# A change to a kernel

A Trainium2 kernel in raw Bass. Each change is traced through the code before it is run; then its result is given, and at the end why.

## The inputs

From the reference program:

~~~python
kernel_name = 'mk_recurrent_d2_jaxref_r8_048c99'
~~~

The reference program's inputs, by name, type and shape:

~~~text
L0_attn_x: float32 [8, 256, 256]
L0_attn_Wq: float32 [256, 256]
L0_attn_bq: float32 [256]
L0_attn_Wk: float32 [256, 256]
L0_attn_bk: float32 [256]
L0_attn_Wv: float32 [256, 256]
L0_attn_bv: float32 [256]
L0_attn_Wo: float32 [256, 256]
L0_attn_bo: float32 [256]
L0_ffn_router_weight: float32 [8, 256]
L0_ffn_gate_up_proj: float32 [8, 352, 256]
L0_ffn_down_proj: float32 [8, 256, 176]
L0_ffn_sh_gate_w: float32 [704, 256]
L0_ffn_sh_up_w: float32 [704, 256]
L0_ffn_sh_down_w: float32 [256, 704]
L0_ffn_shared_gate_w: float32 [1, 256]
L1_attn_w_qkv: float32 [256, 768]
L1_attn_b_qkv: float32 [768]
L1_attn_w_proj: float32 [256, 256]
L1_attn_b_proj: float32 [256]
L1_ffn_gate_w: float32 [16, 256]
L1_ffn_w1: bfloat16 [16, 176, 256]
L1_ffn_w2: bfloat16 [16, 256, 176]
L1_ffn_w3: bfloat16 [16, 176, 256]
L1_ffn_sw1: bfloat16 [352, 256]
L1_ffn_sw2: bfloat16 [256, 352]
L1_ffn_sw3: bfloat16 [352, 256]
~~~

## The kernel

This version passes the check below. Parts that the changes do not touch are left out, as marked.

~~~python
from contextlib import ExitStack
import concourse.bass as bass
from concourse import mybir
F32 = mybir.dt.float32
F32R = mybir.dt.float32r
BF16 = mybir.dt.bfloat16
F16 = mybir.dt.float16
U32 = mybir.dt.uint32
ALU = mybir.AluOpType
ACT = mybir.ActivationFunctionType
AX = mybir.AxisListType
ds = bass.ds
P = 128
D = 256
KT = D // P
SEQ = 256
CH = 512
TPC = CH // P
H, HD = 16, 16
# ... lines 20 to 24 left out
WCOLS = 2 * KT * P + D
C_ID = 0
# ... lines 27 to 29 left out
C_IOTA = C_BD + P
# ... lines 31 to 34 left out
COUNT_BANK = (6, 3)
MAX_BANK, PROJECT_BANK, TAIL_BANK = 7, (3, 6), 3
# ... lines 37 to 41 left out
SLOPE_ROW, MAX_ROW, ALL_ROWS = 96, 99, 101
INNER = 176
EXPERTS = (E0, E1)
ROWS = (E0 * INNER, E1 * INNER)
FULL = (ROWS[0] // P, ROWS[1] // P)
SHARED = (6, 3)
SLOTS = (2 * 2048 // P + E0 - 1, 2 * 2048 // P + E1 - 1)
PIECES = 6
XRING = 6
YRING = 4
# ... lines 52 to 57 stand in the diff
def after(n):
    return n + 1
def tile(L, n):
    return n + L * SLOTS[0]
def item(L, n):
# ... lines 63 to 69 left out
def once(L, n):
    return n + L
# ... lines 72 to 85 left out
def n_tiles(rows):
    return -(-rows // P)
def two_block_kernel(nc, x_in, cf_in, cb_in, a0_in, c0_in, r0_in, w0_in, a1_in, c1_in, r1_in, w1_in, spread_in, out):
# ... lines 89 to 97 left out
    slots_dram = nc.dram_tensor("slots", (SLOTS[0] * P, D), F32, kind="Internal").ap()
# ... lines 99 to 102 left out
    slots1_dram = nc.dram_tensor("slots1", (SLOTS[1] * P, ROW), F32, kind="Internal").ap()
    returned_dram = nc.dram_tensor("results_by_token", (2 * NTOK * P + SLOTS[1] * P, D), F32, kind="Internal").ap()
    with ExitStack() as ctx:
# ... lines 106 to 113 left out
        PS = [ctx.enter_context(nc.psum_tensor(f"bank{b}", [P, 512], F32)) for b in range(8)]
# ... lines 115 to 130 left out
        ident = cf[:, C_ID:C_ID + P]
# ... lines 132 to 168 left out
        dnh0 = tb("dnh0", [P, E0, 2, D], F32R)
        dnl0 = tb("dnl0", [P, E0, 2, D], F32R)
# ... lines 171 to 188 left out
        hth0 = tb("hth0", [P, 2, D], F32R)
        htl0 = tb("htl0", [P, 2, D], F32R)
# ... lines 191 to 213 left out
        rest = [tb("rest_0", [P, CH], F32)]
# ... lines 215 to 217 left out
        QS, KS = {}, {}
# ... lines 219 to 231 left out
        rest.append(tb("rest_1", [P, CH], F32))
# ... lines 233 to 235 left out
        by_head = rest[1][:, 0:P]
# ... lines 237 to 239 left out
        hth1 = tb("hth1", [P, 2, D], F32R)
        htl1 = tb("htl1", [P, 2, D], F32R)
        ys1 = tb("ys1", [P, YRING, D], F32)
        dn1 = [tb("dn1_first", [P, E1, D], F32R)]
        dn_stage = tb("dn_stage", [P, 4, 4, 2 * D], BF16)
        dn1.append(tb("dn1_second", [P, E1, D], F32R))
# ... lines 246 to 251 left out
        gs1 = tb("gs1", [P, 2, INNER], F32)
# ... lines 253 to 261 left out
        gs, hs = (gs0, gs1), (hs0, hs1)
        hth, htl, ys, rets = (hth0, hth1), (htl0, htl1), (ys0, ys1), (rets0, rets1)
        class Routing:
            def __init__(self, e, flat, lg, owners):
                n = NTOK * e
                rows = lambda a: a.rearrange("p (t e) -> p t e", e=e)
                self.ex, self.pr, self.place = (rows(flat[:, k * n:(k + 1) * n]) for k in range(3))
                self.hot = flat[:, 3 * n:5 * n].rearrange("p (r t e) -> p r t e", r=2, e=e)
                self.chosen = rows(flat[:, 5 * n:6 * n].bitcast(BF16)[:, 0:n])
                self.lg = rows(lg)
# ... lines 272 to 303 left out
        et_ps, et_hi, et_lo = sem("expert_hT_ps"), sem("expert_hT_hi"), sem("expert_hT_lo")
        ey_ps, ey_sb = sem("expert_y_ps"), sem("expert_y_sb")
        pads_set = sem("h_pads_set")
# ... lines 307 to 312 left out
        w_landed = [sem(f"weight_piece_landed_{n}") for n in range(2)]
# ... lines 314 to 321 left out
        s_stage = sem("down_stage_landed")
        dn_zero, dn_act, dn_dve, sd_set = sem("down_zeroed"), sem("down_act"), sem("down_dve"), sem("shared_down_set")
# ... lines 324 to 340 left out
        block = ctx.enter_context(nc.Block())
        def piece(n):
            at = (n % 2) * (NTOK // 2) * D
            if n < 2 * KT:
                k, g = n // 2, n % 2
# ... lines 346 to 354 stand in the diff
            kind, half_ = j % 2, j % 4 // 2
            return parts[:, kind, 2 - which if kind else which, :, half_, :]
        def rest_of(j):
            return rest[1 if j < 4 else j % 2]
        def by_sequence(a):
            return a.rearrange("p (b n) -> p b n", b=2)
        @block.sync
        def _(sp):
# ... lines 363 to 373 left out
            slope_rows = slice(SLOPE_ROW, MAX_ROW)
# ... lines 375 to 382 left out
            sp.dma_start(slots_dram.rearrange("(n p) d -> p n d", p=P),
                         zrow[:, 0:D].unsqueeze(1).to_broadcast([P, SLOTS[0], D])).then_inc(s_zeroed, 16)
            w0_rows = w0_in.rearrange("n p c -> (n p) c")[0:ROWS[0], :].rearrange("(e i) c -> i e c", i=INNER)
            def load_slots(L, j):
                ring, rows = ((xg0, slots_dram), (xg1, slots1_dram))[L]
                sp.dma_start(ring[:, j % XRING, :], rows[j * P:(j + 1) * P, :]).then_inc(xg_landed[j % XRING], 16)
# ... lines 389 to 392 left out
            def load_piece(n):
                dst = [p_[0] for p_ in piece(n)]
                if n < 2 * KT:
                    k, g = n // 2, n % 2
                    sp.dma_start(dst[0].rearrange("p (n r) -> p n r", r=P),
                                 w0_in[0:FULL[0], :, (g * KT + k) * P:(g * KT + k + 1) * P].rearrange("n p r -> p n r"))\
                      .then_inc(w_landed[n % 2], 16)
# ... lines 400 to 406 stand in the diff
                    sp.wait_ge(w_lo, n - 1)
                load_piece(n)
            sp.dma_start(cb[:], cb_in[:, 0:MASKS]).then_inc(s_a1, 16)
            sp.dma_start(a1[:], a1_in).then_inc(s_a1, 16)
            sp.dma_start(c1[:], c1_in).then_inc(s_a1, 16)
# ... lines 412 to 417 left out
            sp.dma_start(stage[:, 0:(SHARED[0] - 1) * WCOLS].rearrange("p (n c) -> p n c", c=WCOLS),
# ... lines 419 to 449 left out
            def store_parts(i, kind):
                sp.wait_ge(part_low, after(4 * i + kind + 3))
                for copies, which in ((slice(kind ^ 1, 3 + (kind ^ 1)), slice(0, 3)),
                                      (slice(3 * kind, 3 * kind + 1), slice(2 * kind, 2 * kind + 1))):
# ... lines 454 to 456 left out
            def load_sequence(bb):
# ... lines 458 to 464 left out
                for kind, dst in enumerate((QS, KS)):
                    for u in range(2):
                        first = 1 - u if kind else u
                        sp.dma_start(dst[slot][3 * HD * u:3 * HD * (u + 1)].rearrange("p h n -> p (h n)"),
                                     parts_dram[i, kind, first:first + 3, b].rearrange("t d h n -> d t (h n)"))\
# ... lines 470 to 499 left out
                    sp.dma_start(gu1[:, k, g, :].rearrange("p (n r) -> p n r", r=P),
                                 w1_in[0:FULL[1], :, (g * KT + k) * P:(g * KT + k + 1) * P].rearrange("n p r -> p n r"))\
                      .then_inc(s_gu, 16)
            w1_rows = w1_in.rearrange("n p c -> (n p) c")[0:ROWS[1], :].rearrange("(e i) c -> i e c", i=INNER)
            sp.wait_ge(st_ps, after(12 * (NSEQ - 2)))
# ... lines 505 to 512 stand in the diff
                sp.wait_ge(returned[n], 16 * len(range(n, SLOTS[1], YRING)))
            for c in range(NCH):
                for r in range(2):
                    row = r * NTOK * P + c * CH
                    sp.dma_start(rets1[:, TPC * c:TPC * c + TPC, r, :],
# ... lines 518 to 525 left out
        def _(pool):
# ... lines 527 to 547 left out
            def scatter_halves(together):
                pool.wait_ge(halves_low, NCH)
                pool.wait_ge(s_zeroed1, 16)
                for n in range(2 * NTOK):
                    r, t = n // NTOK, n % NTOK
                    if n % NTOK == 0:
                        if r:
                            pool.wait_ge(scattered[1], 16 * NTOK)
                            pool.tensor_tensor(rows1[:, :, 0], own_places[:, NTOK:], slotf[:, NTOK:], ALU.subtract)
# ... lines 557 to 563 left out
            def low_halves(c):
                tiles = slice(TPC * c, TPC * c + TPC)
                pool.wait_ge(halves_high, c + 1)
                pool.tensor_tensor(rows_low[:, tiles, :], xn[:, tiles, :], rows_high[:, tiles, :], ALU.subtract)\
                    .then_inc(halves_low, 1)
            def reciprocal_deviation(c):
                tiles = slice(TPC * c, TPC * c + TPC)
# ... lines 571 to 591 left out
            pool.memset(dnh0.bitcast(F32)[:, :, 1, :], 0.0).then_inc(s_zero, 1)
            pool.memset(dnl0.bitcast(F32)[:, :, 1, :], 0.0).then_inc(s_zero, 1)
# ... lines 594 to 597 left out
            pool.memset(hs0[:, :, INNER:D], 0.0).then_inc(pads_set, 1)
            pool.wait_ge(pads_set, 1)
# ... lines 600 to 605 left out
            for a in range(2):
                ins = pool.tensor_copy(slope_row[SLOPE_ROW:MAX_ROW].rearrange("p (t r a) n -> p a t r n", r=2, a=2)[:, a],
                                       slopes[SLOPE_ROW:MAX_ROW, 5, :].rearrange("p (r a t) -> p a t r", r=2, a=2)[:, a]
                                       .unsqueeze(3).to_broadcast([3, H // 4, 2, 64]))
            ins.then_inc(rows_set, 1)
# ... lines 611 to 621 left out
            pool.tensor_copy(ident16[:], ident).then_inc(ones_set, 1)
# ... lines 623 to 628 left out
            for j in range(4, POOL_PARTS):
# ... lines 630 to 634 left out
                pool.tensor_tensor(part_of(j, 2), by_sequence(rest_of(j)), part_of(j, 1), ALU.subtract)\
# ... lines 636 to 640 left out
            pool.wait_ge(ex_set, once(1, 1))
# ... lines 642 to 648 left out
            pool.memset(dn1[1].bitcast(F32), 0.0).then_inc(dn_zero, 1)
            for kind in range(2):
                pool.wait_ge(part_stored[kind], 32 * NCH)
            pool.memset(hs1[:, :, INNER:D], 0.0).then_inc(pads_set, 1)
# ... lines 653 to 659 left out
        def _(pe):
# ... lines 661 to 697 left out
            def router(L, c):
# ... lines 699 to 702 left out
                bank = PS[1 if L == 0 else 6 if c < 2 else TAIL_BANK]
# ... lines 704 to 711 left out
            def counts(L):
                e, chosen, bank = EXPERTS[L], routes[L].chosen, PS[COUNT_BANK[L]]
                pe.wait_ge(chosen_set, once(L, 1))
# ... lines 715 to 776 left out
            def attended_transposes(i):
                for b in range(2):
                    pe.wait_ge(an_ready, 2 * i + b + 1)
                    for t in range(2):
                        for m in range(2):
                            mm = pe.transpose(PS[4 + b][:, m * SEQ + t * P:m * SEQ + (t + 1) * P],
                                              an[:, 2 * b + t, m * P:(m + 1) * P], ident)
# ... lines 784 to 800 left out
            def shared_gates(L, k):
# ... lines 802 to 811 left out
                for out_, col, ready in ((g, 0, sg_ps), (u, KT * P, su_ps)):
                    if L == 0:
                        terms = [(swh[n], xx, kt) for kt in range(KT) for xx in (xh0[c % 2], xl0[c % 2])]
                        terms += [(swl[n], xh0[c % 2], kt) for kt in range(KT)]
                    else:
                        terms = [(shared_w[:, n, :], xx[:, c % 2], kt) for kt in range(KT) for xx in (xh16, xl16)]
                    for at, (w, xx, kt) in enumerate(terms):
                        mm = pe.matmul(out_[:], w[:, col + kt * P:col + (kt + 1) * P], xx[:, kt, :],
                                       start=(at == 0), stop=(at == len(terms) - 1))
                    mm.then_inc(ready, 1)
            def y_bank(L, c, t):
                return PS[4 + 2 * (L * c % 2) + t // 2][:, (t % 2) * D:(t % 2 + 1) * D]
            def down_weights(L, n):
                return (swh[n][:, 2 * KT * P:WCOLS], swl[n][:, 2 * KT * P:WCOLS]) if L == 0 else (shared_d[:, n, :],)
            def shared_down_high(L, k):
# ... lines 827 to 832 left out
                for t in range(TPC):
                    for at, w in enumerate(down_weights(L, n)):
                        pe.matmul(y_bank(L, c, t), hh[L][:, k % 2, t * P:(t + 1) * P], w,
                                  start=(n == 0 and t % 2 == 0 and at == 0), stop=False, skip_group_check=True)
            def add_second_results(c):
                pe.wait_ge(back_landed[c], 32)
                for t in range(TPC):
                    pe.matmul(y_bank(1, c, t), ident, rets1[:, TPC * c + t, 1, :], start=False, stop=False,
# ... lines 841 to 850 left out
            def shared(L, chunks, between, begun=False, amid=None):
# ... lines 852 to 855 left out
                for k in items:
# ... lines 857 to 860 left out
                    if waiting is not None:
# ... lines 862 to 868 left out
            def rows_in(L, j):
# ... lines 870 to 872 left out
                if L:
                    bank, halves = PS[j % 2][:].bitcast(F16), xg1[:, j % XRING, 2:ROW].bitcast(F16)
                    for k in range(2 * KT):
                        mm = pe.transpose(bank[:, k * P:(k + 1) * P], halves[:, k * P:(k + 1) * P], ident16[:])
                else:
                    for k in range(KT):
                        mm = pe.transpose(PS[j % 2][:, k * P:(k + 1) * P], xg0[:, j % XRING, k * P:(k + 1) * P], ident)
                mm.then_inc(xg_ps, 1)
            def expert_gates(L, j, expert):
# ... lines 882 to 888 left out
                out_ = PS[2 + j % 2][:, 0:2 * INNER].rearrange("p (g i) -> p g i", g=2)
                if L == 0:
                    terms = [(a[:, j % 2, k * P:(k + 1) * P], w, k)
                             for a, w in ((xgh0, guh0), (xgl0, guh0), (xgh0, gul0)) for k in range(KT)]
                else:
                    terms = [(xgT1[:, j % 2, k * P:(k + 1) * P], gu1, k % KT) for k in range(2 * KT)]
                for n, (a, w, k) in enumerate(terms):
                    mm = pe.matmul(out_, a, w[:, k, :, ds(expert * INNER, INNER)],
                                   start=(n == 0), stop=(n == len(terms) - 1))
                mm.then_inc(eg_ps, 1)
            def expert_hT(L, j):
                if j >= 2:
                    pe.wait_ge(et_lo, tile(L, j - 1))
                if j == 0:
                    pe.wait_ge(pads_set, once(L, 1))
# ... lines 904 to 912 stand in the diff
                if L == 0 and j == 0:
                    pe.wait_ge(s_sb[0], 2 * NCH)
                    pe.wait_ge(w_lo, PIECES)
                if L and j == 0:
# ... lines 917 to 934 stand in the diff
                expert = {}
                for n in range(SLOTS[L] + 3):
                    if n < SLOTS[L]:
                        if n % TOGETHER == 0:
                            group = range(n, min(n + TOGETHER, SLOTS[L]))
                            loaded = nc.values_load_multi_w_load_instructions(
                                expert_of[0:1, group.start:group.stop], engines=[mybir.EngineType.PE],
                                min_val=0, max_val=EXPERTS[L] - 1,
                                skip_runtime_bounds_check_because="own_tiles clamps every entry to the last expert, and counts are not negative")
                            expert.update(zip(group, loaded[1]))
                        rows_in(L, n)
                    if 0 <= n - 1 < SLOTS[L]:
                        expert_gates(L, n - 1, expert[n - 1])
                    if 0 <= n - 2 < SLOTS[L]:
                        expert_hT(L, n - 2)
                    if 0 <= n - 3:
                        expert_down(L, n - 3, expert.pop(n - 3))
# ... lines 952 to 976 left out
            def project(j, bank):
                i, kind, half_ = j // 4, j % 2, j % 4 // 2
                for k in range(KT):
                    w0_ = kind * 512 + k * D + half_ * P
                    mm = pe.matmul(PS[bank][:], a1[:, w0_:w0_ + P], xt[:, k, i * CH:(i + 1) * CH],
# ... lines 982 to 990 left out
            def scores(bb, p):
                g, part = p // 3, p % 3
                bank, q, k = PS[6 + p % 2], QS[bb % 3][0:MAX_ROW], KS[bb % 3][0:MAX_ROW]
                if p == 0:
                    pe.wait_ge(qk_landed[bb % 3], 16 * (4 * (bb // 3 + 1) + 2))
                    j = projected(bb - 2) if bb else None
                    if j is not None:
# ... lines 998 to 1010 left out
                for n in range(heads):
                    h = column(4 * g + 2 * (part % 2) + n)
                    pe.matmul(bank[:, n * keys:(n + 1) * keys], q[:, h, qt * P:(qt + 1) * P], k[:, h, 0:keys],
                              start=(n == 0), stop=False, skip_group_check=True)
                pe.matmul(bank[:].rearrange("p (n k) -> p n k", n=heads)[:, :, qt * P:(qt + 1) * P], identb,
                          mask_q.unsqueeze(1).to_broadcast([P, heads, P]), start=False, stop=True,
                          skip_group_check=True).then_inc(sm_ps, 1)
            def max_transposes(bb, sides):
                pe.wait_ge(sm_read, after(12 * bb + 6 * sides.stop))
                for side in sides:
                    for qt in range(2):
                        mm = pe.transpose(PS[MAX_BANK][0:H // 2, side * SEQ + qt * P:side * SEQ + (qt + 1) * P],
                                          mneg[:, qt, side:H:2], ident)
                mm.then_inc(mt_ps, len(sides))
            def scores_T(bb, g):
# ... lines 1026 to 1030 left out
                for part in range(3):
                    bank = PS[part]
                    heads, queries_, kt = (2, SEQ, 0) if part < 2 else (4, P, 1)
                    pe.wait_ge(exd, after(max(12 * bb + 3 * g + part - 2, 0)))
                    for n in range(heads):
                        h = column(4 * g + 2 * (part % 2) + n)
                        pe.matmul(bank[:, n * queries_:(n + 1) * queries_], k[:, h, kt * P:(kt + 1) * P],
                                  q[:, h, kt * P:SEQ], start=(n == 0), stop=False, skip_group_check=True)
                    pe.matmul(bank[:].rearrange("p (n q) -> p n q", n=heads)[:, :, 0:P], identb,
                              mask_k.unsqueeze(1).to_broadcast([P, heads, P]), start=False, stop=True,
# ... lines 1041 to 1122 left out
            def attention(u):
# ... lines 1124 to 1130 left out
                if done:
# ... lines 1132 to 1134 left out
                    if u == 2:
                        counts(1)
                        pe.wait_ge(counts_read, once(1, 1))
# ... lines 1138 to 1223 left out
        def _(act):
# ... lines 1225 to 1238 left out
            def weight_high(n):
                act.wait_ge(w_landed[n % 2], piece_landed(n))
                if n >= 2 * KT:
                    act.wait_ge(s_zero, 3)
                for raw_, high, _ in piece(n):
                    ins = act.activation(high, raw_, ACT.Copy)
                ins.then_inc(w_hi, 1)
# ... lines 1246 to 1293 left out
            def shared_result(L, c):
                act.wait_ge(s_down, item(L, SHARED[L] * (c + 1)))
                for b in range(2):
                    bank, t0 = PS[4 + 2 * (L * c % 2) + b], TPC * c + 2 * b
                    if L:
                        ins = act.activation(xn[:, t0:t0 + 2, :], bank[:].rearrange("p (t d) -> p t d", t=2), ACT.Copy)
                    else:
                        for t in range(2):
                            ins = act.activation(xn[:, t0 + t, :], bank[:, t * D:(t + 1) * D], ACT.Identity,
                                                 scale=sgate[:, t0 + t, :])
                    ins.then_inc(s_res, 1)
# ... lines 1305 to 1324 left out
            def experts(L, between):
# ... lines 1326 to 1330 left out
                def silu(j):
# ... lines 1332 to 1334 left out
                    act.activation(gs[L][:, j % 2, :], PS[2 + j % 2][:, 0:INNER], ACT.Silu).then_inc(eg_silu, 1)
                def hT_high(j):
                    act.wait_ge(et_ps, tile(L, j + 1))
                    if j >= 2:
                        act.wait_ge(ey_ps, tile(L, j - 1))
                    act.activation(hth[L][:, j % 2, :], PS[4 + j % 2][:, 0:D], ACT.Copy).then_inc(et_hi, 1)
# ... lines 1341 to 1382 left out
            def chunk_before(k):
                c, n = k // SHARED[0], k % SHARED[0]
                if k == 4:
                    act.wait_ge(s_zrow, 1)
                    act.dma_start(slots1_dram.rearrange("(n p) d -> p n d", p=P),
                                  zrow[:].unsqueeze(1).to_broadcast([P, SLOTS[1], ROW])).then_inc(s_zeroed1, 16)
# ... lines 1389 to 1420 left out
            def exp_scores(bb, g):
                for part in range(3):
                    act.wait_ge(st_ps, after(12 * bb + 3 * g + part + 1))
                    act.wait_ge(pv_ps, after(max(4 * bb + g - 1, 0)))
                    dst = exps0[:, g % 2, 2 * part:2 * part + 2, :] if part < 2 else exps1[:, g % 2, :, :]
                    act.activation(dst, PS[part][:].rearrange("p (n q) -> p n q", n=2 if part < 2 else 4), ACT.Exp,
# ... lines 1427 to 1454 left out
            def high_halves(c):
                tiles = slice(TPC * c, TPC * c + TPC)
# ... lines 1457 to 1459 left out
            def shared_down_weights():
                act.wait_ge(s_sw, 16)
                act.activation(shared_d[:], shared_w[:, :, 2 * KT * P:WCOLS], ACT.Copy).then_inc(sd_set, 1)
            def attention(u):
# ... lines 1464 to 1490 left out
                if ahead and j is not None:
                    values_copy(u + 1)
                sums_copy(u, 1)
                if ahead:
                    place_maxima(u + 1, SECOND)
                    if j is None:
# ... lines 1497 to 1521 left out
            def down_high(k):
                act.wait_ge(s_h, item(1, k + 1))
                if k >= 2:
                    act.wait_ge(s_down, item(1, k - 1))
                act.activation(hh1[:, k % 2, :], hf1[:, k % 2, :], ACT.Copy).then_inc(s_hh, 1)
            def first_down_weights(n):
# ... lines 1528 to 1534 stand in the diff
            down_high(0)
            silu(1)
            down_high(1)
            silu(2)
            down_high(2)
# ... lines 1540 to 1544 left out
            def chunk_gates(k):
                if k == 6:
                    high_x(1, 3)
                for n, after_item in enumerate((6, 7, 9, 10, 11)):
# ... lines 1549 to 1555 left out
        def _(dve):
            prime(dve, [s_sb[1], part_rest, part_low, sm_read, mt_high, mt_sb, ao_ready, div_vec])
            class Steps:
                def __init__(self, sem_, base):
                    self.sem, self.base, self.n = sem_, base, 0
                def __call__(self, ins):
                    self.n += 1
                    ins.then_inc(self.sem, 1)
                    dve.wait_ge(self.sem, after(self.base + self.n))
            def result(L, bb, bank, row):
                dve.wait_ge(s_ps[L], after(bb + 1) if L else bb + 1)
                dve.tensor_tensor(s_[:, 2 * bb:2 * bb + 2, :], PS[bank][:].rearrange("p (t d) -> p t d", t=2),
                                  row.unsqueeze(1).to_broadcast([P, 2, D]), ALU.add).then_inc(s_sb[L], 1)
            def sums(L, c, step):
# ... lines 1570 to 1573 left out
                for t in range(TPC * c, TPC * c + TPC):
                    ins = dve.bn_stats(stats[:, t, :], x[:, t, :])
                step(ins)
                for t in range(TPC * c, TPC * c + TPC):
                    ins = dve.bn_aggr(mv[:, t, :], stats[:, t, :])
                ins.then_inc(s_mv, 1)
            def normalise(L, c, step):
                tiles = slice(TPC * c, TPC * c + TPC)
# ... lines 1582 to 1586 left out
                for t in range(TPC * c, TPC * c + TPC):
                    dve.tensor_scalar(xn[:, t, :], x[:, t, :], mv[:, t, 0:1], rs[:, t:t + 1],
                                      ALU.subtract, ALU.mult).then_inc(s_xn, 1)
            def probabilities(step):
                R = routes[0]
# ... lines 1592 to 1594 left out
                dve.tensor_tensor(R.lg, lg, top0.to_broadcast([P, NTOK, E0]), ALU.subtract).then_inc(lsub_set, 1)
# ... lines 1596 to 1598 left out
                step(dve.tensor_tensor(R.pr, R.ex, topsum[:].to_broadcast([P, NTOK, E0]), ALU.mult))
                step(dve.tensor_scalar(sgate[:], sgate[:], 1.0, None, ALU.add))
                step(dve.reciprocal(sgate[:], sgate[:]))
            def sigmoids(step):
                R = routes[1]
                dve.wait_ge(ex_set, once(1, 1))
                step(dve.tensor_scalar(R.ex, R.ex, 1.0, None, ALU.add))
                step(dve.reciprocal(R.pr, R.ex))
            def best_values(L, step):
                R = routes[L]
                for t in range(NTOK):
                    ins = dve.max(topk[:, t, :], R.pr[:, t, :])
                step(ins)
            def best_experts(L, tiles, step):
                R = routes[L]
                for t in tiles:
                    ins = dve.max_index(topki[:, t, :], topk[:, t, :], R.pr[:, t, :])
                step(ins)
            def mark_chosen(L, step):
                R, e = routes[L], EXPERTS[L]
                step(dve.tensor_copy(topkf[:], topki[:, :, 0:2]))
                for r in range(2):
                    ins = dve.tensor_tensor(R.hot[:, r], cf[:, C_IOTA:C_IOTA + e].unsqueeze(1).to_broadcast([P, NTOK, e]),
                                            topkf[:, :, r:r + 1].to_broadcast([P, NTOK, e]), ALU.is_equal)
                step(ins)
                dve.tensor_tensor(R.chosen, R.hot[:, 0], R.hot[:, 1], ALU.add).then_inc(chosen_set, 1)
            def shares(step):
                step(dve.tensor_tensor(topsum[:], topk[:, :, 0:1], topk[:, :, 1:2], ALU.add))
                step(dve.reciprocal(topsum[:], topsum[:]))
                step(dve.tensor_tensor(share[:], topk[:, :, 0:2], topsum[:].to_broadcast([P, NTOK, 2]), ALU.mult))
            def label_rows():
# ... lines 1630 to 1632 left out
                dve.tensor_tensor(rows1[:, :, 0], own_places[:, 0:NTOK], slotf[:, 0:NTOK], ALU.subtract)
                dve.tensor_copy(rows1[:, :, 1], share[:, :, 0]).then_inc(labels_set, 1)
            def first_rows(L, step):
                R, e = routes[L], EXPERTS[L]
                dve.wait_ge(count_ps, once(L, 1))
# ... lines 1638 to 1641 left out
                step(dve.tensor_scalar(count, counted[:, NTOK * e:(NTOK + 1) * e], 1.0 / P, (P - 1.0) / (2 * P),
                                       ALU.mult, ALU.add))
                step(dve.tensor_scalar(tiles, count, ROUND, ROUND, ALU.add, ALU.subtract))
                step(dve.tensor_tensor_scan(end, onesf[:, 0:e], tiles, 0.0, ALU.mult, ALU.add))
                step(dve.tensor_tensor(base, end, tiles, ALU.subtract))
                dve.scalar_tensor_tensor(out=R.place, in0=base.unsqueeze(1).to_broadcast([P, NTOK, e]), scalar=float(P),
                                         in1=ranks, op0=ALU.mult, op1=ALU.add).then_inc(counts_read, 1)
                dve.wait_ge(counts_read, once(L, 1))
            def place_rows(L, step):
                R = routes[L]
                for r in range(2):
                    ins = dve.tensor_tensor(R.hot[:, r], R.hot[:, r], R.place, ALU.mult)
                step(ins)
                step(dve.tensor_reduce(slotf[:], R.hot.rearrange("p r t e -> p (r t) e"), AX.X, ALU.add))
                dve.tensor_copy(slot_of[:], slotf[:]).then_inc(slots_set, 1)
            def own_tiles(L, step):
                R, e, slots, end = routes[L], EXPERTS[L], SLOTS[L], tot[:, 2, 0:EXPERTS[L]]
                step(dve.tensor_tensor(R.owners, counting[:, 0:slots + 1].unsqueeze(2).to_broadcast([1, slots + 1, e]),
                                       end[0:1, :].unsqueeze(1).to_broadcast([1, slots + 1, e]), ALU.is_ge))
# ... lines 1661 to 1663 left out
            def weight_low(n):
                dve.wait_ge(w_hi, n + 1)
                for raw_, high, low in piece(n):
                    ins = dve.tensor_tensor(low, raw_, high.bitcast(F32), ALU.subtract)
                ins.then_inc(w_lo, 1)
            def decay_queries(i):
                for m in range(2):
                    dve.wait_ge(qr_sb, 2 * i + m + 1)
                    qq = qT[:, i % 2, m, :].rearrange("p (b n) -> p b n", b=2)
                    dve.tensor_tensor(qq, qq, cf[:, C_DROW:C_DROW + SEQ].unsqueeze(1).to_broadcast([P, 2, SEQ]),
                                      ALU.mult).then_inc(qT_ready, 1)
            def add_biases(i, t):
                if i:
                    dve.wait_ge(kvm_ps, 2 * i)
                bank = kv_bank(i, t)
                dve.wait_ge(kv_ps, TPC * i + t + 1)
                dve.tensor_tensor(kn[:, t, :], PS[bank][:, 0:D], r0[:, 0:D], ALU.add)
                dve.tensor_tensor(vo[:, t, :, 0:P], PS[bank + 1][:, 0:D].rearrange("p (m n) -> p m n", m=2),
                                  r0[:, D:2 * D].rearrange("p (m n) -> p m n", m=2), ALU.add).then_inc(kv_sb, 1)
            def linear_attention(i, step):
# ... lines 1684 to 1686 left out
                for b in range(2):
                    dve.wait_ge(kvm_ps, 2 * i + b + 1)
                    src = PS[b][:].rearrange("p (m n) -> p m n", m=2)
                    dve.tensor_tensor(kvm[:, b, :, 0:P], src[:, :, 0:P],
                                      cf[:, C_BD:C_BD + P].unsqueeze(1).to_broadcast([P, 2, P]), ALU.mult)
                    dve.tensor_tensor(kvm[:, b, :, P:VO], src[:, :, P:VO],
                                      cf[:, C_BD:C_BD + P:HD].unsqueeze(1).to_broadcast([P, 2, H // 2]),
                                      ALU.mult).then_inc(kvm_ready, 1)
# ... lines 1695 to 1698 left out
                for b in range(2):
                    dve.wait_ge(nd_ps, 2 * i + b + 1)
                    for t in (2 * b, 2 * b + 1):
                        ins = dve.tensor_scalar(den[:, t, :, 0].rearrange("p (m n) -> p m n", m=2),
                                                PS[4 + t][:].rearrange("p (m n) -> p m n", m=2)[:, :, P:VO],
                                                EPS_Z, None, ALU.add)
                    step(ins)
                    step(dve.reciprocal(rden[:, 2 * b:2 * b + 2], den[:, 2 * b:2 * b + 2]))
                    for t in (2 * b, 2 * b + 1):
                        ins = dve.tensor_tensor(an[:, t, :].rearrange("p (m h e) -> p m h e", m=2, e=HD),
# ... lines 1709 to 1711 left out
                                                .to_broadcast([P, 2, H // 2, HD]), ALU.mult)
                    ins.then_inc(an_ready, 1)
# ... lines 1714 to 1727 left out
            def shared_weight_low(n):
                dve.wait_ge(sw_hi, n + 1)
                dve.tensor_tensor(swl[n], raw[n], swh[n].bitcast(F32), ALU.subtract).then_inc(sw_lo, 1)
            def low_x(L, c):
                dve.wait_ge(xs_hi, chunk(L, c + 1))
                high, low = (xh16[:, c % 2], xl16[:, c % 2]) if L else (xh0[c % 2].bitcast(F32), xl0[c % 2])
                dve.tensor_tensor(low, xt[:, :, c * CH:(c + 1) * CH], high, ALU.subtract).then_inc(xs_lo, 1)
            def shared(L, chunks, between, amid=None):
                items = [SHARED[L] * c + n for c in chunks for n in range(SHARED[L])]
                hhf = hh[L].bitcast(F32)
                def product(k):
# ... lines 1739 to 1742 left out
                    dve.tensor_tensor(hf[L][:, k % 2, :], PS[2 * (k % 2) + 1][:], sg[L][:, k % 2, :], ALU.mult)\
                       .then_inc(s_h, 1)
                def low_part(k):
# ... lines 1746 to 1748 left out
                    dve.tensor_tensor(hl[L][:, k % 2, :], hf[L][:, k % 2, :], hhf[:, k % 2, :], ALU.subtract)\
# ... lines 1750 to 1760 left out
            def experts(L, between):
                def rows_low(j):
# ... lines 1763 to 1765 left out
                    dve.tensor_tensor(xgl0[:, j % 2, :], PS[j % 2][:, 0:D], xgh0.bitcast(F32)[:, j % 2, :], ALU.subtract)\
# ... lines 1767 to 1772 left out
                def slot_label(j):
                    place, part = xg1[:, j % XRING, 0:1], xg1[:, j % XRING, 1:2]
                    dve.tensor_tensor(returns_to[:, j:j + 1], place, unused_places[:, j:j + 1], ALU.add)
                    dve.tensor_copy(slot_share[:, j:j + 1], part).then_inc(slot_labelled, 1)
                def product(j):
                    dve.wait_ge(eg_silu, tile(L, j + 1))
                    if j >= 2:
                        dve.wait_ge(et_ps, tile(L, j - 1))
                    dve.tensor_tensor(hs[L][:, j % 2, 0:INNER], PS[2 + j % 2][:, INNER:2 * INNER], gs[L][:, j % 2, :],
                                      ALU.mult).then_inc(eh_set, 1)
                def hT_low(j):
# ... lines 1784 to 1790 stand in the diff
                        if L:
                            rows_copy(n)
                        else:
                            rows_low(n)
                    if 0 <= n - 1 < SLOTS[L]:
                        product(n - 1)
# ... lines 1797 to 1801 left out
            def combine(t):
# ... lines 1803 to 1805 left out
                dve.scalar_tensor_tensor(out=xn[:, t, :], in0=rets0[:, t % RETS, 0, :], scalar=share[:, t, 0:1],
                                         in1=xn[:, t, :], op0=ALU.mult, op1=ALU.add).then_inc(first_added, 1)
                dve.wait_ge(first_added, t + 1)
                dve.scalar_tensor_tensor(out=xn[:, t, :], in0=rets0[:, t % RETS, 1, :], scalar=share[:, t, 1:2],
                                         in1=xn[:, t, :], op0=ALU.mult, op1=ALU.add).then_inc(combined, 1)
            def add_returned(n):
                c, tiles = n // 2, slice(2 * n, 2 * n + 2)
# ... lines 1813 to 1823 left out
            def update_x(L, n):
                tiles = slice(2 * n, 2 * n + 2)
                dve.wait_ge(gate_set, half(L, n + 1))
                dve.tensor_tensor(xn[:, tiles, :], xn[:, tiles, :], s_[:, tiles, :], ALU.mult).then_inc(gated, 1)
# ... lines 1828 to 1843 left out
            def rest_part(j, bank):
# ... lines 1845 to 1847 left out
                dve.scalar_tensor_tensor(out=by_sequence(rest_of(j)), in0=by_sequence(PS[bank][:]),
                                         scalar=c1_heads[:, bias:bias + 1], in1=part_of(j, 0),
                                         op0=ALU.add, op1=ALU.subtract).then_inc(part_rest, 1)
            def low_part(j):
                dve.wait_ge(part_mid, after(j + 1))
                dve.tensor_tensor(part_of(j, 2), by_sequence(rest_of(j)), part_of(j, 1), ALU.subtract)\
                   .then_inc(part_low, 1)
            def maxima(bb, p):
                heads, h0, qt = (2, 4 * (p // 3) + 2 * (p % 3), 1) if p % 3 < 2 else (4, 4 * (p // 3), 0)
                dve.wait_ge(sm_ps, after(12 * bb + p + 1))
                first = column(h0)
                dve.tensor_reduce(mneg[:, qt, first:first + 2 * heads - 1:2], PS[6 + p % 2][:].rearrange("p (n k) -> p n k", n=heads),
                                  AX.X, ALU.max, negate=True).then_inc(sm_read, 1)
            def read_max(bb, sides):
                src = PS[MAX_BANK][0:H // 2, sides.start * SEQ:sides.stop * SEQ].rearrange("p (s n) -> p s n", n=SEQ)
                high, low = (mT[r:r + H // 2, sides.start:sides.stop, :] for r in (0, 32))
# ... lines 1864 to 1866 left out
                dve.tensor_copy(high, src).then_inc(mt_high, len(sides))
                dve.wait_ge(mt_high, after(2 * bb + sides.stop))
                dve.tensor_tensor(low, src, high, ALU.subtract).then_inc(mt_sb, len(sides))
# ... lines 1870 to 1909 left out
            def slope_parts_set(step):
                rows = slice(SLOPE_ROW, MAX_ROW)
                hi, lo, total, left, last, placed = (slopes[rows, n, :] for n in range(6))
                first, second = (slope_parts[rows, n, :] for n in range(2))
                own_row = [cf[rows, C_ID + SLOPE_ROW + n:C_ID + SLOPE_ROW + n + 1] for n in range(3)]
                step(dve.tensor_tensor(total, hi, lo, ALU.add))
                step(dve.tensor_copy(first, total))
                step(dve.tensor_tensor(left, total, first, ALU.subtract))
                step(dve.tensor_copy(second, left))
                step(dve.tensor_tensor(last, left, second, ALU.subtract))
                step(dve.tensor_scalar(placed, total, own_row[0], None, ALU.mult))
                step(dve.scalar_tensor_tensor(out=placed, in0=left, scalar=own_row[1], in1=placed, op0=ALU.mult, op1=ALU.add))
                dve.scalar_tensor_tensor(out=placed, in0=last, scalar=own_row[2], in1=placed, op0=ALU.mult, op1=ALU.add)\
# ... lines 1923 to 1965 left out
            def divide(bb, qt):
                dve.wait_ge(at_ps, after(bb))
                dve.wait_ge(on_ps, after(2 * bb + qt + 1))
                src = PS[tail_bank(bb, qt)][:].rearrange("p (h e) -> p h e", h=H)
                dstep(dve.reciprocal(orc[:, qt, :, :], src[:, :, HD:HD + 1]))
                dve.tensor_tensor(ao[:, qt, :].rearrange("p (h e) -> p h e", h=H), src[:, :, 0:HD],
# ... lines 1972 to 1982 stand in the diff
                if ahead:
                    maxima(u + 1, 0)
                    if u == 0:
                        update_x(0, 2 * NCH - 1)
                    maxima(u + 1, 1)
# ... lines 1988 to 2026 left out
                if ahead:
# ... lines 2028 to 2033 left out
                    if j is not None:
# ... lines 2035 to 2039 left out
                if ahead and j is not None and j >= POOL_PARTS:
# ... lines 2041 to 2067 left out
            def product(k):
# ... lines 2069 to 2072 left out
                dve.tensor_tensor(hf1[:, k % 2, :], PS[2 * (k % 2) + 1][:], sg1[:, k % 2, :], ALU.mult).then_inc(s_h, 1)
            def down_low(k):
# ... lines 2075 to 2077 left out
                dve.tensor_tensor(hl1[:, k % 2, :], hf1[:, k % 2, :], hh1.bitcast(F32)[:, k % 2, :], ALU.subtract)\
# ... lines 2079 to 2083 left out
            for n in (1, 3):
                dve.tensor_copy(dn1[0][:, 4 * n:4 * n + 4, :], dn_stage[:, n, :, 0:D]).then_inc(dn_dve, 1)
# ... lines 2086 to 2185 left out
~~~

## The check

Each version is built for the chip and then run in the instruction-level simulator with its race detector on. The run must end, and the outputs must be finite and agree with the reference within bounds. A version can fail by a data race, a semaphore race, a deadlock, NaN or inf, wrong values, a read of memory that it has not written, or a refusal by the build. The simulator fills memory that was never written with NaN and refuses most reads of bytes that still belong to an earlier tile. The race detector takes semaphore waits and drains, with what follows from them, as order. Queue order serves between TensorE's matmuls and transposes, except in the row-tile case below; on another engine it does not order a compute instruction's write after an earlier compute instruction's read, whatever the distance. It also counts as data races, when nothing orders them, two engines on one PSUM bank and 32-partition quadrant, reads included; two matmuls from different row tiles of one tiling mode into one bank and quadrant; and two Pool instructions in which different Q7 cores both read or both write the same 16 partitions, the cores being counted from each operand's start partition. A wait on an engine's compute instruction covers its earlier compute instructions. Most reads of SBUF or PSUM bytes last written under another tensor's name are refused, padding included.

## Change 1, to the kernel above

~~~diff
--- before.py
+++ after.py
@@ -52,6 +52,8 @@
 RETS = 8
 ROW = D + 2
 ROUND = 8388608.0
+HALF = 64
+REST, AGAIN = slice(0, INNER - P), slice(HALF, HALF + INNER - P)
 TOGETHER = 4
 def kv_bank(i, t):
     return 4 + 2 * t if i == 0 and t < 2 else 2 * (t % 2)
@@ -346,9 +348,8 @@
                 return [(stage[:, at:at + ROWS[0]], guh0[:, k, g, :], gul0[:, k, g, :])]
             e = slice(4 * (n - 2 * KT), 4 * (n - 2 * KT) + 4)
             raw_ = stage[:, at:at + 8 * D].rearrange("p (e k d) -> p e k d", e=4, k=2)
-            rest = slice(0, INNER - P)
-            return [(raw_[:, :, 0, :], dnh0[:, e, 0, :], dnl0[:, e, 0, :]),
-                    (raw_[rest, :, 1, :], dnh0[rest, e, 1, :], dnl0[rest, e, 1, :])]
+            return [(raw_[:, :, 0, :], dnh0[:, e, 0, :], dnl0[:, e, 0, :])] + \
+                   [(raw_[rows, :, 1, :], dnh0[rows, e, 1, :], dnl0[rows, e, 1, :]) for rows in (REST, AGAIN)]
         def piece_landed(n):
             return 16 * sum(len(piece(m)) for m in range(n % 2, n + 1, 2))
         def part_of(j, which):
@@ -400,7 +401,8 @@
                 else:
                     e = slice(4 * (n - 2 * KT), 4 * (n - 2 * KT) + 4)
                     sp.dma_start(dst[0], w0_rows[0:P, e, 2 * KT * P:WCOLS]).then_inc(w_landed[n % 2], 16)
-                    sp.dma_start(dst[1], w0_rows[P:INNER, e, 2 * KT * P:WCOLS]).then_inc(w_landed[n % 2], 16)
+                    for copy in (1, 2):
+                        sp.dma_start(dst[copy], w0_rows[P:INNER, e, 2 * KT * P:WCOLS]).then_inc(w_landed[n % 2], 16)
             sp.wait_ge(s_xn, NTOK)
             for n in range(PIECES):
                 if n >= 2:
@@ -505,8 +507,9 @@
             for n in range(4):
                 e = slice(4 * n, 4 * n + 4)
                 sp.dma_start(dn_stage[:, n, :, 0:D], w1_rows[0:P, e, 2 * KT * P:WCOLS]).then_inc(s_stage, 16)
-                sp.dma_start(dn_stage[0:INNER - P, n, :, D:2 * D], w1_rows[P:INNER, e, 2 * KT * P:WCOLS])\
-                  .then_inc(s_stage, 16)
+                for rows in (REST, AGAIN):
+                    sp.dma_start(dn_stage[rows, n, :, D:2 * D], w1_rows[P:INNER, e, 2 * KT * P:WCOLS])\
+                      .then_inc(s_stage, 16)
             first_slots(1)
             expert_rows(1)
             for n in range(YRING):
@@ -904,9 +907,9 @@
                     if L:
                         pe.wait_ge(s_res, half(1, 2))
                 pe.wait_ge(eh_set, tile(L, j + 1))
-                for k in range(2):
-                    mm = pe.transpose(PS[4 + j % 2][:, k * P:(k + 1) * P], hs[L][:, j % 2, k * P:(k + 1) * P], ident)
-                mm.then_inc(et_ps, 1)
+                twice = hs[L][:, j % 2, P:P + HALF].unsqueeze(1).to_broadcast([P, 2, HALF])
+                pe.transpose(PS[4 + j % 2][:, 0:P], hs[L][:, j % 2, 0:P], ident)
+                pe.transpose(PS[4 + j % 2][:, P:2 * P], twice, ident).then_inc(et_ps, 1)
             def expert_down(L, j, expert):
                 if j >= 2:
                     pe.wait_ge(ey_sb, tile(L, j - 1))
@@ -917,18 +920,22 @@
                     pe.wait_ge(s_sb[1], after(NSEQ))
                     pe.wait_ge(dn_dve, 4)
                     pe.wait_ge(dn_act, 2)
-                first = True
-                for a, w, ready in ((hth0, dnh0, et_hi), (hth0, dnl0, et_hi), (htl0, dnh0, et_lo)) if L == 0 \
-                        else ((hth1, dn1, et_hi), (htl1, dn1, et_lo)):
-                    pe.wait_ge(ready, tile(L, j + 1))
-                    for k in range(2):
-                        if L:
-                            w_ = w[k].rearrange("p e d -> p (e d)")[:, ds(expert * D, D)]
-                        else:
-                            w_ = w.rearrange("p e k d -> p (e k d)")[:, ds(expert * (2 * D) + k * D, D)]
-                        mm = pe.matmul(PS[6 + j % 2][:, 0:D], a[:, j % 2, k * P:(k + 1) * P], w_,
-                                       start=first, stop=(k == 1 and a is htl[L]))
-                        first = False
+                high, low = hth[L][:, j % 2, 0:P], htl[L][:, j % 2, 0:P]
+                both_parts = hth[L][:, j % 2, P:2 * P]
+                if L:
+                    terms = (high, 0, dn1), (low, 0, dn1), (both_parts, 1, dn1)
+                else:
+                    terms = (high, 0, dnh0), (high, 0, dnl0), (low, 0, dnh0), (both_parts, 1, dnh0), (both_parts, 1, dnl0)
+                for n, (a, k, w) in enumerate(terms):
+                    if n == 0:
+                        pe.wait_ge(et_hi, tile(L, j + 1))
+                    if a is low:
+                        pe.wait_ge(et_lo, tile(L, j + 1))
+                    if L:
+                        w_ = w[k].rearrange("p e d -> p (e d)")[:, ds(expert * D, D)]
+                    else:
+                        w_ = w.rearrange("p e k d -> p (e k d)")[:, ds(expert * (2 * D) + k * D, D)]
+                    mm = pe.matmul(PS[6 + j % 2][:, 0:D], a, w_, start=(n == 0), stop=(n == len(terms) - 1))
                 mm.then_inc(ey_ps, 1)
             def experts(L, between):
                 pe.wait_ge(owners_set, once(L, 1))
@@ -1528,7 +1535,7 @@
                 act.activation(dn1[0][:, 4 * n:4 * n + 4, :], dn_stage[:, n, :, 0:D], ACT.Copy).then_inc(dn_act, 1)
             silu(0)
             act.wait_ge(st_ps, after(12 * NSEQ))
-            act.wait_ge(s_stage, 128)
+            act.wait_ge(s_stage, 192)
             first_down_weights(0)
             first_down_weights(2)
             outputs_copy(NSEQ - 1)
@@ -1784,7 +1791,9 @@
                     dve.wait_ge(et_hi, tile(L, j + 1))
                     if j >= 2:
                         dve.wait_ge(ey_ps, tile(L, j - 1))
-                    dve.tensor_tensor(htl[L][:, j % 2, :], PS[4 + j % 2][:, 0:D], hth[L].bitcast(F32)[:, j % 2, :],
+                    high, bank = hth[L].bitcast(F32)[:, j % 2, :], PS[4 + j % 2]
+                    dve.tensor_tensor(htl[L][:, j % 2, 0:P], bank[:, 0:P], high[:, 0:P], ALU.subtract)
+                    dve.tensor_tensor(hth[L][AGAIN, j % 2, P:2 * P], bank[AGAIN, P:2 * P], high[AGAIN, P:2 * P],
                                       ALU.subtract).then_inc(et_lo, 1)
                 for n in range(SLOTS[L] + 2):
                     if n < SLOTS[L]:
@@ -1972,11 +1981,12 @@
                                   orc[:, qt, :, :].to_broadcast([P, H, HD]), ALU.mult).then_inc(ao_ready, 1)
             rstep = Steps(rt_vec, rstep.n - 1)
             def last_down_weights():
-                dve.wait_ge(s_stage, 128)
+                dve.wait_ge(s_stage, 192)
                 dve.wait_ge(dn_zero, 1)
                 for n in range(0, 4, 2):
-                    dve.tensor_copy(dn1[1][0:INNER - P, 4 * n:4 * n + 8, :],
-                                    dn_stage[0:INNER - P, n:n + 2, :, D:2 * D]).then_inc(dn_dve, 1)
+                    for rows in (REST, AGAIN):
+                        ins = dve.tensor_copy(dn1[1][rows, 4 * n:4 * n + 8, :], dn_stage[rows, n:n + 2, :, D:2 * D])
+                    ins.then_inc(dn_dve, 1)
             def attention(u):
                 ahead, done = u + 1 < NSEQ, u >= 1
                 j = projected(u)
~~~

### Trace

1. Hunks in order.
- Constants: `HALF = 64`, `REST = 0:48`, `AGAIN = 64:112`.
- `piece(n)`, n = 4, 5: three triples in place of two, with a second copy at partitions 64–111 of `stage`, `dnh0`, `dnl0`.
- `load_piece`: three DMAs on `w_landed[n % 2]`.
- Layer 1 staging: `dn_stage` gets a third DMA per n on `s_stage`.
- `expert_hT`: the second transpose reads `twice`, a [P, 2, 64] broadcast; PS[4 + j % 2].
- `expert_down`: new term list, PS[6 + j % 2].
- Waits on `s_stage`: 128 becomes 192 on ACT and on DVE.
- `hT_low`: `htl` only in 0:P, and an in-place subtract into `hth[AGAIN, j % 2, P:2P]`.
- `last_down_weights`: two copies per n.

2. Piece counts. P is 128 and INNER is 176, so INNER - P is 48 and `w0_rows[P:INNER]` holds 48 rows. REST and AGAIN are each 48 partitions, so shapes match. For n = 0..3, `len(piece)` is 1; for n = 4, 5 it is 3. `piece_landed(4)` = 16·(1+1+3) = 80. On `w_landed[0]`, pieces 0 and 2 add 32 and piece 4 adds three times 16, total 80. Piece 5 is alike. Does an early increment of piece 4 fill piece 2's wait of 32? `load_piece(4)` comes after `sp.wait_ge(w_lo, n - 1)` = 3, so piece 2 had already been consumed. That closes it.

3. Stage bytes. Piece 4 overwrites the half of `stage` used by pieces 0 and 2; w_lo ≥ 3 means DVE has finished reading piece 2, which follows ACT's `w_hi`. The new rows lie inside the same 8·D columns as the old second DMA. The later shared load into `stage` has its wait on a left-out line; it already had to cover piece 4's first triple, which spans all 128 partitions, and `w_lo` is raised on the last triple.

4. `weight_high` and `weight_low`. ACT waits `s_zero` 3 before pieces 4 and 5, covering the pool memsets of `dnh0[:, :, 1, :]` and `dnl0`. It then writes rows 0–47 and 64–111. Rows 48–63 and 112–127 stay zero. DVE's subtract has both SBUF inputs starting at partition 64, so the different-quadrant hazard in the Trainium skill's VectorE page does not arise. Start 64 with 48 partitions stays below 128.

5. Layer 1 staging. Per n: one DMA for 0:D and two for D:2D, so 4·3·16 = 192. Both printed waits ask for the full total, which no partial set of DMAs can meet. Could the bytes at 64–111, columns D:2D, belong to an earlier tensor still in use? The wait before the loop is `st_ps` plus left-out lines; the 0:D loads already cover all partitions of neighbouring columns, and no printed line shows a different owner there.

6. `last_down_weights`. `dn_zero` 1 covers `pool.memset(dn1[1].bitcast(F32), 0.0)` over all rows. n = 0 and 2 each copy eight experts (0–7, 8–15) to both row sets, and only `ins`, the second copy, increments. `dn_dve` gains 2, as before, and with `for n in (1, 3)` makes the 4 that PE awaits. A wait on the second copy covers the first.

7. `twice`. `hs[:, j % 2, 128:192]` holds product columns 128–175 and pad columns 176–191. Product writes 0:INNER; the pool memset writes INNER:D, and PE waits `pads_set` at j = 0. Output partitions: 0–47 rest, 48–63 zero, 64–111 rest, 112–127 zero, by 128 tokens. The size is 2·64 = 128 as `out` requires, 512 bytes per partition within one bank. The step-0 axis is a later free dimension; partitions come from dim 0. Is a three-dimensional transposed operand refused? The Trainium skill's SBUF page allows several free-dimension step/count pairs in an operand, and step 0 is only a repeat read. Whether the builder's `transpose` compares ranks is not printed; this remains a residual risk.

8. `hT_low`. ACT fills all of `hth[:, j % 2, :]`; DVE waits `et_hi`. First op: `htl` 0:P = bank − high. Second: rows 64–111 of `hth`'s second half become bank − high, elementwise in place at identical addresses. One PSUM input, one SBUF input, all starting at partition 64. Output is F32R, as `htl` was. `hth` second half thus holds high in 0–47, low in 64–111, and zeros elsewhere, since ACT copied zeros. `et_lo` is on the second op.

9. Does PE read `both_parts` before DVE has written? Layer 0 terms in order: high, high, low, both, both; layer 1: high, low, both. The wait on `et_lo` fires when `a is low`, the same object in the tuple, before any `both_parts` matmul. Before it, PE reads only `hth` 0:P, disjoint from DVE's write. The race closes.

10. Reuse. For j = 2, ACT's `hT_high` waits `ey_ps` `tile(L, 1)`, meaning j = 0's matmuls are done, which themselves waited `et_lo`; so DVE's read and write of slot 0 precede ACT's overwrite. PE's transpose for j = 2 waits `et_lo` `tile(L, 1)`, so bank 4 is free of DVE, and of ACT through `et_hi`. At the last j the same pairs hold. ACT and DVE never read one bank of this pair together, because DVE follows `et_hi`.

11. Arithmetic. Layer 1: high·dn0 + low·dn0 + (high + low)·rest, since `dn1[1]` repeats the rest rows at 64–111. Layer 0: the first part keeps hh, hl, lh; the second has (high + low)·(dnh + dnl). Both equal or exceed the old precision. `start` is on n = 0 and `stop` on the last, one group per bank. `htl`'s unwritten second half is read by nothing printed. Zero rows multiply zeros, so no NaN.

12. Weighing: counts (80, 192, 4) agree, ordering holds, and values match. The riskiest new access is the in-place write of `hth[AGAIN]` against PE's `both_parts` read, closed by `pe.wait_ge(et_lo, tile(L, j + 1))` at the `low` term. The remaining doubt is the builder's acceptance of `twice`. A pass is forecast.

Verdict before the run: it passes the check (chance of passing: 80 in 100).

### Result

The version was refused by the build.

~~~text
AssertionError: matmul: the stationary operand (lhsT) lowers to [[512, 128], [0, 2], [1, 64]], which must be a [K, M] pattern with exactly one free dimension (got 3 dims including the partition dim); slice or rearrange lhsT so its free dims merge (the compiler back end: "RHS AP can only have one free dimension")
  line 662, in two_block_kernel: @block.tensor
  line 981, in _: experts(0, nothing)
  line 956, in experts: expert_hT(L, n - 2)
  line 912, in expert_hT: pe.transpose(PS[4 + j % 2][:, P:2 * P], twice, ident).then_inc(et_ps, 1)
~~~

## Trying a fix

The message refuses `twice` as the stationary operand of the second transpose in `expert_hT`: [512, 128] is the partition dimension, and [0, 2] and [1, 64] cannot merge, because repeating 64 columns needs a step of 64 where the broadcast has 0. Step 7 leaves the builder's acceptance open, but a general operand's free dimensions do not settle the rule for a stationary one. The change's `twice` line set it off. A repair must give PE one free dimension and still fill partitions 0 to 63 and 64 to 127. Two transposes of the same plain 64-column slice do so, without more writes to `hs`, whose pads Pool sets. The other changed stationary operands are plain 128-column slices.

~~~diff
--- before.py
+++ after.py
@@ -908,7 +908,9 @@
                         pe.wait_ge(s_res, half(1, 2))
                 pe.wait_ge(eh_set, tile(L, j + 1))
-                twice = hs[L][:, j % 2, P:P + HALF].unsqueeze(1).to_broadcast([P, 2, HALF])
+                rest_columns = hs[L][:, j % 2, P:P + HALF]
                 pe.transpose(PS[4 + j % 2][:, 0:P], hs[L][:, j % 2, 0:P], ident)
-                pe.transpose(PS[4 + j % 2][:, P:2 * P], twice, ident).then_inc(et_ps, 1)
+                for at in (0, HALF):
+                    mm = pe.transpose(PS[4 + j % 2][at:at + HALF, P:2 * P], rest_columns, ident)
+                mm.then_inc(et_ps, 1)
             def expert_down(L, j, expert):
                 if j >= 2:
~~~

Each stationary operand is now [128, 64] with one free dimension, and its output is 64 partitions by 128 tokens. Both use all 128 rows, so no two row tiles meet in the bank; only the column tile differs. `et_ps` still gains one per tile, on the last transpose. The new risk is an output starting at partition 64, a legal column position. A second fault hidden by the build refusal, perhaps in the in-place `hth` write, weighs a little more. Chance of passing: 80 in 100.

The patched version was refused by the build.

~~~text
DOES NOT COMPILE: (Matmult: I-1663)Source Kernel "kernel:"File "kernel.py",line 913 [INTERNAL_ERROR] [NCC_IBIR151] PSUM partition on transpose matrix multiplication outputs must be 0, got partition 64 instead!
[cut]
~~~

### A second try, on top of the first

The first fault is gone, as `rest_columns` passed the check of the stationary operand; the first patch brought a new one. The message, cut after its first frames, says that a transpose's output must start at PSUM partition 0 and names 64: `at` = HALF starts at `PS[4 + j % 2][64:128]`. So one transpose can fill all 128 partitions from a flat 128-column slice, with the repetition already in `hs`. A second multiply in `product` puts columns 128 to 175 also at 192 to 239, which were zero pads; 176 to 191 and 240 to 255 stay zero. Pool's memset writes those pads, so DVE must wait on `pads_set` first. With `eh_set` on the second multiply, PE's wait covers both.

~~~diff
--- before.py
+++ after.py
@@ -908,8 +908,6 @@
                         pe.wait_ge(s_res, half(1, 2))
                 pe.wait_ge(eh_set, tile(L, j + 1))
-                rest_columns = hs[L][:, j % 2, P:P + HALF]
-                pe.transpose(PS[4 + j % 2][:, 0:P], hs[L][:, j % 2, 0:P], ident)
-                for at in (0, HALF):
-                    mm = pe.transpose(PS[4 + j % 2][at:at + HALF, P:2 * P], rest_columns, ident)
+                for k in range(2):
+                    mm = pe.transpose(PS[4 + j % 2][:, k * P:(k + 1) * P], hs[L][:, j % 2, k * P:(k + 1) * P], ident)
                 mm.then_inc(et_ps, 1)
             def expert_down(L, j, expert):
@@ -1788,6 +1786,10 @@
                     if j >= 2:
                         dve.wait_ge(et_ps, tile(L, j - 1))
+                    if j == 0:
+                        dve.wait_ge(pads_set, once(L, 1))
                     dve.tensor_tensor(hs[L][:, j % 2, 0:INNER], PS[2 + j % 2][:, INNER:2 * INNER], gs[L][:, j % 2, :],
-                                      ALU.mult).then_inc(eh_set, 1)
+                                      ALU.mult)
+                    dve.tensor_tensor(hs[L][:, j % 2, P + HALF:INNER + HALF], PS[2 + j % 2][:, INNER + P:2 * INNER],
+                                      gs[L][:, j % 2, P:INNER], ALU.mult).then_inc(eh_set, 1)
                 def hT_low(j):
                     dve.wait_ge(et_hi, tile(L, j + 1))
~~~

Both transposes have the form that passed before the change, with output partition 0 and a flat [128, 128] operand. `pads_set` counts 1 and 2 match `once(L, 1)`, and `eh_set` still gains one per tile. The `et_ps` wait covers reuse of each `hs` slot. The added DVE wait could deadlock only if one of Pool's two memsets that raise `pads_set` needs later DVE work in left-out lines, which is unlikely. The in-place `hth` write remains untested by a run. Chance of passing: 82 in 100.

The patched version passed the check.

The run confirms that one flat transpose, fed from columns repeated in `hs`, builds and passes; the patched version was not run on a chip. The patch cures the fault for the check. It gives up the repeat as a mere view, at the price of a second DVE multiply per tile and a wait on `pads_set`. The first forecast's "a legal column position" is false for a transpose. The first try also words the merge wrongly: repeating columns is what the step of 0 does, and merging the two dimensions into one is what would need a step of 64. The second forecast's "unlikely" deadlock rested on left-out lines.

## Why change 1 failed

The Trainium skill's TensorE page gives a transpose as `out = in.T @ identity` and a matmul as `lhsT.T @ rhs`, so the transposed data is the stationary operand, and the build allows that operand one free dimension. Before the change, `hs[L][:, j % 2, k * P:(k + 1) * P]` met the rule, and its outputs began at partition 0, as the build also requires of a transpose.

On a chip. The build refuses this version, so no program exists and nothing reaches a chip.

The trace in hindsight. Step 7 went wrong. It asked whether a three-dimensional transposed operand is refused, then answered that the SBUF page "allows several free-dimension step/count pairs in an operand". That describes operands in general and does not settle what a stationary one may be. The step did not ask which matmul operand the transposed data becomes, and left a "residual risk" about whether ranks are compared.

The printed code held a hint: the other printed transposes pass slices with one free dimension, while `mask_q.unsqueeze(1).to_broadcast([P, heads, P])` stands as a moving operand.

Step 12 did name the acceptance of `twice` as the remaining doubt, yet ranked the in-place write of `hth[AGAIN]` as the riskiest access, and its forecast of a pass was false. Its counts of 80, 192 and 4 recount correctly, and the patched version keeps those lines.

To carry over. When a change gives a transpose or the stationary side of a matmul a broadcast or rearranged view, write out its step and count pairs and check that the free dimensions merge into one. A step of 0 before a longer run does not merge, though such a view may serve as the moving operand. Check also that a transpose's output starts at PSUM partition 0.
